# A change to a kernel

A Trainium2 kernel in raw Bass. Each change is traced through the code before it is run; then its result is given, and at the end why.

## The inputs

The reference program's inputs, by name, type and shape:

~~~text
x: float32 [8, 512, 256]
ctx_1024: float32 [8, 512, 256]
mask_BxSxS2_if1: int32 [8, 512, 512]
L0_ffn_gate_w: float32 [8, 256]
L0_ffn_gate_up_proj: float32 [8, 2048, 256]
L0_ffn_down_proj: float32 [8, 256, 1024]
L1_xattn_Wq: float32 [256, 256]
L1_xattn_bq: float32 [256]
L1_xattn_Wk: float32 [256, 256]
L1_xattn_bk: float32 [256]
L1_xattn_Wv: float32 [256, 256]
L1_xattn_bv: float32 [256]
L1_xattn_Wo: float32 [256, 256]
L1_xattn_bo: float32 [256]
L1_ffn_Wq: float32 [256, 512]
L1_ffn_Wkv: float32 [256, 1024]
L1_ffn_Ws: float32 [256, 8]
L1_ffn_Wo: float32 [8, 64, 256]
L1_ffn_bo: float32 [8, 256]
~~~

## The kernel

This version passes the check below. Parts that the changes do not touch are left out, as marked.

~~~python
from contextlib import ExitStack
import concourse.bass as bass
from concourse import mybir
ALU = mybir.AluOpType
ACT = mybir.ActivationFunctionType
AX = mybir.AxisListType
F32 = mybir.dt.float32
BF16 = mybir.dt.bfloat16
F32R = mybir.dt.float32r
I32 = mybir.dt.int32
U32 = mybir.dt.uint32
P = 128
B, S, D = 8, 512, 256
KC = D // P
TB = S // P
NT = B * TB
# ... lines 17 to 19 left out
XT = 2 * P
# ... lines 21 to 23 left out
HEADS, DK = 16, 16
G, HG = 4, 4
SH, SDK, STOP = 8, 64, 3
# ... lines 27 to 30 left out
    def sb(self, name, shape, dt=F32):
        return self.ctx.enter_context(self.nc.sbuf_tensor(f"{self.tag}_{name}", shape, dt))
# ... lines 33 to 37 left out
def constants(nc, ident, before, ones, iota8):
    with ExitStack() as ctx:
        m = Names(nc, ctx, "const")
        filled, done = m.sem("filled"), m.sem("done")
# ... lines 42 to 63 left out
def feature_attention(nc, io, x_in, ctxT_in, x, stats, ident, k_d, v_d):
    with ExitStack() as ctx:
        m = Names(nc, ctx, "fa")
        st6 = m.sb("st6", [P, NT, 6])
        mv = m.sb("mv", [P, NT, 2])
        std = m.sb("std", [P, NT])
        rstd = m.sb("rstd", [P, NT])
# ... lines 71 to 75 left out
        k1 = m.sb("k1", [P, KC, S])
# ... lines 77 to 215 left out
        def _(dve):
# ... lines 217 to 266 left out
            def add(b, par):
# ... lines 268 to 291 left out
    for w, part in blocks:
# ... lines 293 to 296 left out
    for w, part in blocks:
        last = pool.tensor_tensor(part[:, 1, :], w, part[:, 0, :].bitcast(F32), ALU.subtract)
    last.then_inc(w_ready, 1)
def route(nc, io, rows, outs, x, stats, ident, before, ones, iota8, xn, weight, place, tile_at, row_base, raw, parts, w_in, heads_done, w_ready):
    with ExitStack() as ctx:
        m = Names(nc, ctx, "rt")
        mv = m.sb("mv", [P, NT, 2])
        std, rstd, eps = m.sb("std", [P, NT]), m.sb("rstd", [P, NT]), m.sb("eps", [P, 1])
# ... lines 305 to 401 left out
        def _(act):
# ... lines 403 to 405 left out
            for t in range(NT):
# ... lines 407 to 410 left out
                if t >= 2 * TB and t % 2 == 0:
                    i = (t - 2 * TB) // 2
                    w, part = pieces[i]
# ... lines 414 to 429 left out
        def _(dve):
# ... lines 431 to 472 left out
            def low(i):
                dve.wait_ge(piece_ready if i < len(pieces) - 1 else heads_done, i + 1 if i < len(pieces) - 1 else 1)
                w, part = pieces[i]
                return dve.tensor_tensor(part[:, 1, :], w, part[:, 0, :].bitcast(F32), ALU.subtract)
# ... lines 477 to 524 left out
def experts(nc, io, rows, outs, ident, ones, tile_at, row_base, bias, flag, raw, parts, w_in, w_more, heads_done, w_ready, done_sems):
    with ExitStack() as ctx:
        m = Names(nc, ctx, "ex")
        gu_p, dn_p = parts
        H = XT // P
        xin = m.sb("xin", [P, H, D])
        xp = m.sb("xp", [P, 2, KC, XT], F32R)
# ... lines 532 to 546 left out
        x_in, xtp_ready, xh_ready, xl_ready, g_ready, s_ready, u_ready, h_ready, hh_ready, hl_ready, yp_ready, y_ready, stored = (
# ... lines 548 to 616 left out
        def _(act):
            def head():
                act.copy(xp[:, 0, :, :], xtp[:, :, :]).then_inc(xh_ready, 1)
# ... lines 620 to 652 left out
        def _(dve):
# ... lines 654 to 656 left out
            def low(n, q):
                dve.wait_ge(hh_ready, n)
                dve.tensor_tensor(hp[:, 1, 2 * q:2 * q + 2, :], h[:, 2 * q:2 * q + 2, :], hp[:, 0, 2 * q:2 * q + 2, :].bitcast(F32),
                                  ALU.subtract).then_inc(hl_ready, 1)
# ... lines 661 to 683 left out
def cross_attention(nc, io, outs, x, weight, place, ident, ones, bias, flag, q_d, k_d, v_d, weights, w_in, s_weights, s_wo):
    with ExitStack() as ctx:
        m = Names(nc, ctx, "ca")
        HALF, RM = P // 2, 3 * DK
# ... lines 688 to 694 left out
        st6, mv, rstd, wk1 = m.sb("st6", [P, TB, 6]), m.sb("mv", [P, TB, 2]), m.sb("rstd", [P, TB]), m.sb("wk1", [P, 5, TB])
        xn, xT = m.sb("xn", [P, TB, D]), m.sb("xT", [P, KC, S])
# ... lines 697 to 715 left out
        av, misc = m.ps("av", [P, S]), m.ps("misc", [P, S])
        set_up, set_late, bvb_ready = m.sem("set_up"), m.sem("set_late"), m.sem("bvb_ready")
        picked, ve_ready, wk_set = m.sem("picked"), m.sem("ve_ready"), m.sem("wk_set")
        gathered = [m.sem(f"gathered{i}") for i in range(2)]
        first_in, added, st_ready, mv_ready, rs_step = (m.sem(n) for n in ("first_in", "added", "st_ready", "mv_ready", "rs_step"))
# ... lines 721 to 725 left out
        stack_in = [m.sem(f"stack_in{g}") for g in range(G)]
# ... lines 727 to 730 left out
        misc_full, misc_free = m.sem("misc_full"), m.sem("misc_free")
        sw_in, swh_ready, swl_ready = m.sem("sw_in"), m.sem("swh_ready"), m.sem("swl_ready")
        block = ctx.enter_context(nc.Block())
        SETUP = 3 + 2 * G
        LOAD = 16 * 14
# ... lines 736 to 741 left out
        FIRST = [("xT0", 0, None), ("xT1", 0, None), ("rv", 0, None), ("q0", 0, None), ("q1", 0, None), ("bo", 0, 0), ("xT0", 1, 2), ("xT1", 1, 3),
# ... lines 743 to 752 left out
        def _(sp):
# ... lines 754 to 766 left out
            def load_k(g, b):
                for j in range(2):
                    for r in range(3):
                        lo = j * HALF + r * DK
                        sp.dma_start(k_stack[g][lo:lo + DK, :, :].bitcast(F32), rows_of(k_d, b, r // 2, j, g)).then_inc(stack_in[g], 16)
                    lo = j * HALF + RM
                    sp.dma_start(q_stack[g][lo:lo + 2, :, :].bitcast(F32),
                                 zrow[:, :].rearrange("p (a n) -> p a n", a=1).to_broadcast([2, HG // 2, S])).then_inc(stack_in[g], 16)
            def load_q(g, b):
                for j in range(2):
                    for r in range(3):
                        lo = j * HALF + r * DK
                        sp.dma_start(q_stack[g][lo:lo + DK, :, :].bitcast(F32), rows_of(q_d, b, r % 2, j, g)).then_inc(stack_in[g], 16)
# ... lines 780 to 789 left out
            sp.wait_ge(set_up, SETUP)
# ... lines 791 to 821 left out
            for g in range(G):
                sp.wait_ge(stack_in[g], (B + 1) * LOAD)
# ... lines 824 to 830 left out
        def _(pe):
            def bank_free(n):
                if not (isinstance(n, int) and n == 0):
                    pe.wait_ge(misc_free, n)
            def max_rows(n, a, par):
                bank_free(n)
                pe.wait_ge(max_done, a * RUNS + RUNS + 2)
                pe.transpose(misc[0:HG * TB, 0:P], negmax[:, par, :, :, :].rearrange("p j i t -> p (j i t)"), ident[:, :]).then_inc(misc_full, 1)
# ... lines 839 to 875 left out
            def score_a(g, b, s, a, masked):
                r, t, i, j = s // 2, s // HG, s % 2, 1 - s // 2 % 2
                rows = slice(j * HALF, (j + 1) * HALF)
                if s == 0:
                    pe.wait_ge(stack_in[g], b * LOAD + LOAD)
# ... lines 881 to 905 left out
            def all_units(masked):
# ... lines 907 to 916 left out
                with pe.Fori(0, B) as b:
                    for g in range(G):
                        u = b * G + g
                        for r in range(RUNS):
# ... lines 921 to 933 left out
                            for n, name in jobs_at(g, r):
                                job = b * nj + (nf + n)
# ... lines 936 to 946 left out
            pe.wait_ge(set_up, SETUP)
# ... lines 948 to 968 left out
        def _(act):
            def load_k(g):
                for j in range(2):
                    for r in range(3):
                        lo = j * HALF + r * DK
                        act.dma_start(k_stack[g][lo:lo + DK, :, :].bitcast(F32),
                                      k_d[r // 2 * D + g * HG * DK:r // 2 * D + (g + 1) * HG * DK, :].rearrange("(i j d) n -> j d i n", j=2, d=DK)[j]).then_inc(stack_in[g], 16)
                    lo = j * HALF + RM
                    act.dma_start(q_stack[g][lo:lo + 2, :, :].bitcast(F32),
                                  zrow[:, :].rearrange("p (a n) -> p a n", a=1).to_broadcast([2, HG // 2, S])).then_inc(stack_in[g], 16)
            def evacuate(n, name, b):
                c = int(name[-1]) if name != "m" else 0
                act.wait_ge(misc_full, n + 1)
                if name == "m":
                    act.copy(mfull[:, :], misc[0:HG * TB, 0:P]).then_inc(misc_free, 1)
                elif name[0] == "t":
                    act.copy(outT[:, c, :], misc[:, :]).then_inc(misc_free, 1)
                else:
                    act.copy(xT[:, c, :], misc[:, :]).then_inc(misc_free, 1)
            def take(u, n):
                act.wait_ge(av_done, u * TB + TB)
                act.wait_ge(misc_full, n)
                act.copy(avs[:, :], av[:, :]).then_inc(av_free, 1)
            for g in range(G):
                act.activation(q_stack[g][:, :, :].rearrange("p i (t n) -> p (i t) n", n=P),
                               ones[:, :].rearrange("p (a n) -> p a n", a=1).to_broadcast([P, 2 * TB, P]), ACT.Copy, scale=0.0).then_inc(set_up, 1)
            act.wait_ge(set_up, SETUP)
# ... lines 996 to 1022 left out
        def _(pool):
            def root(b):
                pool.wait_ge(mv_ready, b * TB + TB)
                pool.tensor_tensor(wk1[:, 2, :], mv[:, :, 1], wk1[:, 3, :], ALU.add).then_inc(ve_ready, 1)
                pool.wait_ge(ve_ready, b + 1)
                pool.tensor_tensor(wk1[:, 0, :], wk1[:, 2, :], wk1[:, 4, :], ALU.pow).then_inc(rs_step, 1)
            def split_q(c, n, b):
                pool.wait_ge(misc_free, n + 1)
# ... lines 1031 to 1035 left out
                pool.tensor_tensor(qp[:, 0, c, :].rearrange("p (t n) -> p t n", n=P), qf[:, c, :].rearrange("p (t n) -> p t n", n=P),
                                   ones[:, :].rearrange("p (a n) -> p a n", a=1).to_broadcast([P, TB, P]), ALU.mult).then_inc(q_head, 1)
                pool.wait_ge(q_head, b * KC + c + 1)
                pool.tensor_tensor(qp[:, 1, c, :], qf[:, c, :], qp[:, 0, c, :].bitcast(F32), ALU.subtract).then_inc(qp_ready, 1)
            def split_rows(n, g, a):
                pool.wait_ge(misc_free, n + 1)
                if not (isinstance(a, int) and a == 0):
                    pool.wait_ge(m_in, a * 64)
                pool.tensor_tensor(mrow[:, 0, :], mfull[:, :], ones[0:HG * TB, :], ALU.mult).then_inc(mh_ready, 1)
                pool.wait_ge(mh_ready, a + 1)
                pool.tensor_tensor(mrow[:, 1, :], mfull[:, :], mrow[:, 0, :].bitcast(F32), ALU.subtract).then_inc(ml_ready, 1)
# ... lines 1047 to 1053 left out
            def add_bias(b):
                pool.wait_ge(xn_ready, b * TB + TB)
                pool.tensor_tensor(x[:, bass.ds(b * TB, TB), :], x[:, bass.ds(b * TB, TB), :],
                                   bo[:, :].rearrange("p (a n) -> p a n", a=1).to_broadcast([P, TB, D]), ALU.add).then_inc(bo_added, 1)
# ... lines 1058 to 1100 left out
            for n in s_weights:
                pool.tensor_tensor(s_weights[n][:, 0, :, :].rearrange("p c (t n) -> p (c t) n", n=P), s_raw[n][:, :, :].rearrange("p c (t n) -> p (c t) n", n=P),
                                   ones[:, :].rearrange("p (a n) -> p a n", a=1).to_broadcast([P, KC * SH * SDK // P, P]), ALU.mult).then_inc(swh_ready, 1)
            for i, n in enumerate(s_weights):
                pool.wait_ge(swh_ready, i + 1)
                pool.tensor_tensor(s_weights[n][:, 1, :, :], s_raw[n][:, :, :], s_weights[n][:, 0, :, :].bitcast(F32), ALU.subtract).then_inc(swl_ready, 1)
            pool.wait_ge(swl_ready, 3)
        @block.vector
        def _(dve):
            def one(t):
                return slice(t, t + 1) if isinstance(t, int) else bass.ds(t, 1)
            def absorb(b, step, tiles, i, count):
                for tile in tiles:
                    t = b * TB + tile
                    if step < 2:
# ... lines 1116 to 1119 left out
                        dve.scalar_tensor_tensor(out=x[:, one(t), :], in0=got[i][:, tile, step, :], scalar=weight[:, step, one(t)],
                                                 in1=x[:, one(t), :], op0=ALU.mult, op1=ALU.add).then_inc(added if step else first_in, 1)
                    elif step == 2:
# ... lines 1123 to 1125 left out
                        dve.bn_stats(st6[:, tile, :], x[:, one(t), :]).then_inc(st_ready, 1)
                    else:
# ... lines 1128 to 1130 left out
                        dve.bn_aggr(mv[:, tile, :], st6[:, tile, :]).then_inc(mv_ready, 1)
            def deviation(b):
                y, z = wk1[:, 0, :], wk1[:, 1, :]
                dve.wait_ge(rs_step, b * 5 + 1)
                dve.tensor_tensor(z, y, y, ALU.mult).then_inc(rs_step, 1)
                dve.wait_ge(rs_step, b * 5 + 2)
                dve.tensor_tensor(z, wk1[:, 2, :], z, ALU.mult).then_inc(rs_step, 1)
                dve.wait_ge(rs_step, b * 5 + 3)
                dve.tensor_scalar(z, z, -0.5, 1.5, ALU.mult, ALU.add).then_inc(rs_step, 1)
                dve.wait_ge(rs_step, b * 5 + 4)
                dve.tensor_tensor(rstd[:, :], y, z, ALU.mult).then_inc(rs_step, 1)
            def normalise(b, mean_b, tiles=range(TB), last=False):
                for i in tiles:
                    t = mean_b * TB + i
                    dve.wait_ge(rs_step, B * 5 if last else b * 5 + 5)
                    dve.tensor_scalar(xn[:, i, :], x[:, one(t), :], mv[:, i, 0:1],
                                      rstd[:, i:i + 1], ALU.subtract, ALU.mult).then_inc(xn_ready, 1)
# ... lines 1148 to 1150 left out
            def evacuate(n, name, b, a, bx, bx_free=None):
                dve.wait_ge(misc_full, n + 1)
                c = int(name[-1]) if name[-1].isdigit() else 0
                if name == "bo":
                    dve.tensor_tensor(bo[:, :], misc[:, 0:D], bo[:, :], ALU.add).then_inc(misc_free, 1)
                elif name == "rv":
                    dve.tensor_scalar(rv[:, :], misc[:, :], 0.5 - S, None, ALU.is_gt).then_inc(misc_free, 1)
                elif name[0] == "q":
                    if not (isinstance(b, int) and b == 0):
                        dve.wait_ge(qp_ready, b * KC)
                    dve.scalar_tensor_tensor(out=qf[:, c, :], in0=misc[:, :], scalar=bq[:, c:c + 1], in1=rv[:, :],
                                             op0=ALU.add, op1=ALU.mult).then_inc(misc_free, 1)
                elif name[0] == "n":
# ... lines 1164 to 1166 left out
                    dve.tensor_tensor(on[:, :, (c - 1) % G * HG * DK:((c - 1) % G + 1) * HG * DK].rearrange("p t (h d) -> p t h d", d=DK),
                                      heads[:, :, :, 0:DK],
                                      rec[:, :, :].rearrange("p t (h a) -> p t h a", a=1).to_broadcast([P, TB, HG, DK]),
                                      ALU.mult).then_inc(misc_free, 1)
                else:
                    dve.wait_ge(bo_added, bx_free)
                    t = bx * TB + 2 * c
                    dve.tensor_tensor(x[:, bass.ds(t, 2), :], misc[:, :].rearrange("p (t n) -> p t n", t=2),
                                      x[:, bass.ds(t, 2), :], ALU.add).then_inc(misc_free, 1)
            dve.memset(tiny16[:, :], -1.0 / MASKED).then_inc(set_up, 1)
            dve.memset(wk1[:, 3, :], EPS).then_inc(wk_set, 1)
            dve.memset(wk1[:, 4, :], -0.5).then_inc(wk_set, 1)
            dve.tensor_copy(ident16[:, :], ident[:, :]).then_inc(set_up, 1)
            for g in range(G):
                dve.memset(k_stack[g][:, :, :].bitcast(F32), 1.0).then_inc(set_up, 1)
            dve.memset(zrow[:, :], 0.0).then_inc(set_up, 1)
# ... lines 1183 to 1215 left out
            def units(b, more):
# ... lines 1217 to 1220 left out
                for g in range(G):
                    u = b * G + g
                    for r in range(RUNS):
# ... lines 1224 to 1233 left out
                        if more and (g, r) == (3, 6):
                            deviation(b + AHEAD)
# ... lines 1236 to 1242 left out
            dve.wait_ge(misc_free, B * nj + nf + len(LAST))
def self_attention(nc, io, x, mv, rstd, ident, ones, iota8, xT_d, gT_d, weights, wo, bo3):
    with ExitStack() as ctx:
        m = Names(nc, ctx, "sa")
        C = SH // 2
        H = SDK
        sel2 = m.sb("sel2", [P, SH * H], F32R)
        gparts = m.sb("gparts", [P, S], F32R)
        identr = m.sb("identr", [P, P], F32R)
# ... lines 1252 to 1257 stand in the diff
        parts, mrow = m.sb("parts", [P, 2, P], F32R), m.sb("mrow", [4 * TB, P], F32R)
        gbias = m.sb("gbias", [P, S], F32R)
        pr = m.sb("pr", [P, TB, 2, S])
        acc = m.sb("acc", [P, 2, S])
        avs, sumS = m.sb("avs", [P, S]), m.sb("sumS", [P, S])
        rec, factor = m.sb("rec", [P, S]), m.sb("factor", [P, S])
# ... lines 1264 to 1270 stand in the diff
        hot = m.sb("hot", [P, STOP, NT, SH])
# ... lines 1272 to 1277 stand in the diff
        bo, boh, bol = spare[32:32 + SH, 0:D], spare[32:32 + SH, D:2 * D].bitcast(F32R), spare[32:32 + SH, 2 * D:3 * D].bitcast(F32R)
        xn = outT[:, :, :].rearrange("p (i c) s -> p i (c s)", i=2).rearrange("p i (t d) -> p i t d", d=D)
        xp = pr[:, :, :, :].bitcast(F32R).rearrange("p (i r) c s -> p i r c s", i=2)
        na = [m.ps(f"na{i}", [P, S]) for i in range(2)]
        st = [m.ps(f"st{i}", [P, 2, S]) for i in range(2)]
        av, misc = m.ps("av", [P, S]), m.ps("misc", [P, S])
        lg = av[:, 0:NT * SH].rearrange("p (t e) -> p t e", e=SH)
        set_up, sel_set, sel_in = m.sem("set_up"), m.sem("sel_set"), m.sem("sel_in")
        xT_in, gT_in = m.sem("xT_in"), m.sem("gT_in")
        head_ready = m.sem("head_ready")
        stack_in = [m.sem(f"stack_in{c}") for c in range(C)]
# ... lines 1289 to 1292 left out
        misc_full, misc_free = m.sem("misc_full"), m.sem("misc_free")
        out_done = m.sem("out_done")
        m_in, gb_in = m.sem("m_in"), m.sem("gb_in")
        st_ready, mv_ready, ve_ready, rs_step, wk_set = (m.sem(n) for n in ("st_ready", "mv_ready", "ve_ready", "rs_step", "wk_set"))
        xn_ready, turned, xt_ready, xh_ready, xl_ready = (m.sem(n) for n in ("xn_ready", "turned", "xt_ready", "xh_ready", "xl_ready"))
        lg_ready, sig_ready, step, gate_ready, gtp_ready, gs_ready = (
            m.sem(n) for n in ("lg_ready", "sig_ready", "step", "gate_ready", "gtp_ready", "gs_ready"))
        x_put, gs_put = [m.sem(f"x_put{i}") for i in range(2)], [m.sem(f"gs_put{i}") for i in range(2)]
        ws_in, bo_in, boh_ready, bol_ready, bo_put, bo3_set = (m.sem(n) for n in ("ws_in", "bo_in", "boh_ready", "bol_ready", "bo_put", "bo3_set"))
        block = ctx.enter_context(nc.Block())
        SETUP = 7 + 2 * C
        out = io["out"].rearrange("(t p) d -> p t d", p=P)
        SLOTS = 2 * TB
        LOAD = 16 * 13
        JOBS = []
        for g in range(C):
            JOBS += {0: [("q", 0, 1), ("k", 0, 3), ("sum", 0, 5), ("v2a", 0, 6), ("m", 0, 7), ("v2b", 0, 8), ("gate", 0, 10)],
                     1: [("q", 1, 1), ("k", 1, 3), ("sum", 1, 5), ("o0", 1, 6), ("m", 1, 7), ("o1", 1, 8), ("gate", 1, 10)],
                     2: [("q", 2, 1), ("k", 2, 3), ("sum", 2, 5), ("m", 2, 6), ("v0a", 2, 7), ("gate", 2, 9)],
                     3: [("q", 3, 1), ("k", 3, 3), ("sum", 3, 5), ("m", 3, 6), ("v0b", 3, 7), ("gate", 3, 9)]}[g]
# ... lines 1313 to 1320 stand in the diff
            return b * nj + (nf + next(n for n, j in enumerate(JOBS) if j[0] == name and j[1] == g))
        def jobs_at(g, p):
            return [j[0] for j in JOBS if j[1:] == (g, p)]
        def last_job(name):
            return B * nj + nf + LAST.index(name)
        @block.sync
        def _(sp):
            def load_x(n):
                sp.dma_start(xT[:, :, :, :].bitcast(F32), xT_d.rearrange("(r c p) n -> p r c n", r=2, p=P)[:, :, :, bass.ds(n, S)]).then_inc(xT_in, 16)
# ... lines 1330 to 1349 stand in the diff
            sp.wait_ge(set_up, SETUP)
            for i in range(2):
                sp.dma_start(sel2[i * SH:(i + 1) * SH, :].bitcast(F32), sel[:, :]).then_inc(sel_in, 16)
            sp.wait_ge(bo3_set, 1)
            sp.wait_ge(boh_ready, 1)
# ... lines 1355 to 1371 stand in the diff
            for i in range(2):
                sp.wait_ge(gs_put[i], 16 * (B // 2))
# ... lines 1374 to 1380 stand in the diff
                        load_x(after)
                        sp.wait_ge(misc_full, job(b, g, "gate") + 1)
                        load_gates(gparts, b, gT_in)
                    if g == 2:
                        sp.dma_start(out[:, bass.ds(((b + (B - 1)) % B) * TB, TB), :], x[:, bass.ds(((b + (B - 1)) % B) * TB, TB), :]).then_inc(out_done, 16)
                    if g == 1:
                        sp.wait_ge(misc_full, job(b, g, "o1") + 1)
                        load_gates(gbias, b, gb_in)
            sp.wait_ge(misc_free, last_job("o1") + 1)
# ... lines 1390 to 1392 left out
            for c in range(C):
                sp.wait_ge(stack_in[c], LOAD * (B + 1 if c < 3 else B))
            sp.wait_ge(xT_in, 16 * (B + 1))
# ... lines 1396 to 1399 left out
        def _(pe):
            def bank_free(n):
                if not (isinstance(n, int) and n == 0):
                    pe.wait_ge(misc_free, n)
            def max_rows(n, a, par):
                bank_free(n)
                pe.wait_ge(ml_ready, a + 1)
                pe.matmul(misc[:, 0:P], parts[:, par, :], identr[:, :], start=True, stop=True).then_inc(misc_full, 1)
            def project(n, name, c, b):
                bank_free(n)
                if name[0] == "v":
                    c0, lo = int(name[1]), "ab".index(name[2]) * 2
                    for t in range(2):
                        tok = (lo + t) * P
                        for i in range(KC):
                            for wr, xr in TERMS:
                                last = pe.matmul(misc[:, t * D:(t + 1) * D], xT[:, xr, i, tok:tok + P], weights["sWv"][:, wr, i, c0 * P:(c0 + 2) * P],
                                                 start=(i == 0 and (wr, xr) == TERMS[0]), stop=(i == KC - 1 and (wr, xr) == TERMS[-1]))
                else:
                    if name == "q" and isinstance(b, int):
                        pe.wait_ge(xl_ready, KC)
                    elif name == "q":
                        pe.wait_ge(xT_in, b * 16 + 16)
# ... lines 1423 to 1434 left out
            def gates(n, c):
                bank_free(n)
                pe.matmul(misc[:, :], sel2[:, c * P:(c + 1) * P], gparts[:, :], start=True, stop=True).then_inc(misc_full, 1)
# ... lines 1438 to 1447 left out
            def score_a(c, b, s, a):
                h, t = s // TB, s % TB
                if s == 0:
                    pe.wait_ge(stack_in[c], b * LOAD + LOAD)
                pe.wait_ge(max_done, a * SLOTS + (s + 1))
                pe.matmul(na[s % 2][:, :], q1[c][:, h, t * P:(t + 1) * P], k1[c][:, h, :], start=True, stop=False)
                pe.matmul(na[s % 2][:, :], q2[c][:, h, t * P:(t + 1) * P], k2[c][:, h, :], start=False, stop=True).then_inc(na_full, 1)
            def score_b(c, s, u):
# ... lines 1456 to 1460 left out
                last = pe.matmul(out, k2[c][:, h, t * P:(t + 1) * P], q2[c][:, h, :], start=False, stop=True)
                if h:
                    last.then_inc(st_full, 1)
            def values(c, t):
                for h in range(2):
                    last = pe.matmul(av[h * H:(h + 1) * H, :], vw[:, c, t, h * H:(h + 1) * H], pr[:, t, h, :],
# ... lines 1467 to 1483 left out
            def turn_gates(b):
# ... lines 1485 to 1489 left out
                for i in range(TB):
                    last = pe.transpose(st[b % 2][0:2 * SH, 0, i * P:(i + 1) * P], gate2[:, b * TB + i, :], ident[:, :])
                last.then_inc(gtp_ready, 1)
            for what in PE_ORDER:
                n = int(what[1])
                if what[0] == "t":
                    turn(n)
# ... lines 1497 to 1502 stand in the diff
                    for b in range(n * B // 2, (n + 1) * B // 2):
                        turn_gates(b)
# ... lines 1505 to 1512 stand in the diff
                values(C - 1, i)
            pe.wait_ge(gs_ready, B)
            pe.wait_ge(sel_in, 32)
            pe.wait_ge(bo_put, 16 * 3)
            def jobs(g, p, b):
                u = b * C + g
                for name in jobs_at(g, p):
                    n = job(b, g, name)
                    if name[0] == "m":
                        max_rows(n, u + 1, (g + 1) % 2)
                    elif name == "sum":
                        sums(n, u)
                    elif name == "gate":
# ... lines 1526 to 1528 left out
                    elif name[0] == "o":
# ... lines 1530 to 1558 left out
            for i in range(2):
                output(last_job(f"o{i}"), B, i)
        @block.scalar
        def _(act):
            def head(n, name, k, prev):
# ... lines 1564 to 1570 stand in the diff
                act.copy(vw[:, c0:c0 + 2, lo:lo + 2, :].rearrange("p c t n -> p t c n"),
                         misc[:, :].rearrange("p (t c n) -> p t c n", t=2, n=P)).then_inc(misc_free, 1)
            def sum_out(n, u):
                act.wait_ge(misc_full, n + 1)
                act.wait_ge(rec_ready, u * 2 + 2)
                act.copy(sumS[:, :], misc[:, :]).then_inc(misc_free, 1)
            def take(u):
                act.wait_ge(av_done, u * TB + 4)
                act.wait_ge(outT_ready, u + 1)
                act.copy(avs[:, :], av[:, :]).then_inc(av_free, 1)
            def m_out(n, c, a):
                act.wait_ge(misc_full, n + 1)
                if not (isinstance(a, int) and a == 0):
                    act.wait_ge(m_in, a * 32)
                act.copy(mrow[:, :], misc[0:4 * TB, 0:P]).then_inc(misc_free, 1)
                act.wait_ge(misc_free, n + 1)
                for r in range(2):
                    act.dma_start(q2[c][H + r:H + r + 1, :, :].bitcast(F32).rearrange("a h (t n) -> a (h t) n", n=P),
                                  mrow[r * 2 * TB:(r + 1) * 2 * TB, :].bitcast(F32)).then_inc(m_in, 16)
            def take_turned(b):
                for c in range(KC):
                    act.wait_ge(turned, b * KC + c + 1)
                    if c == 0 and b >= 2:
                        act.wait_ge(lg_ready, b - 1)
                        act.wait_ge(xl_ready, (b - 1) * KC)
                    act.copy(xt[b % 2][c], st[b % 2][:, c, :]).then_inc(xt_ready, 1)
                if b >= 3:
                    act.wait_ge(x_put[b % 2], 16 * ((b - 1) // 2))
                for c in range(KC):
# ... lines 1600 to 1606 stand in the diff
            act.copy(boh, bo).then_inc(boh_ready, 1)
            def take_logits(n):
                act.wait_ge(lg_ready, (n + 1) * B // 2)
                act.activation(sig[:, n * HALF:(n + 1) * HALF, :], lg[:, n * HALF:(n + 1) * HALF, :], ACT.Exp, scale=-1.0).then_inc(sig_ready, 1)
            for what in PE_ORDER:
                n = int(what[1])
                if what[0] == "t":
                    take_turned(n)
                elif what == "l3":
                    take_logits(0)
                elif what == "l7":
                    take_logits(1)
                elif what[0] == "j":
                    name = FIRST[n]
                    c = n // 2
# ... lines 1622 to 1630 stand in the diff
                        if b >= 2:
                            act.wait_ge(gs_put[b % 2], 16 * (b // 2))
                        act.copy(gs[:, b % 2, :], st[b % 2][0:2 * SH, 0, :]).then_inc(gs_ready, 1)
            act.wait_ge(x_put[0], 16 * (B // 2 - 1))
            act.wait_ge(x_put[1], 16 * (B // 2))
            def jobs(g, p, b):
                for name in jobs_at(g, p):
                    n = job(b, g, name)
                    if name == "sum":
                        sum_out(n, b * C + g)
                    elif name in "qk":
                        head(n, name, None, (stack_in[(g + 2) % C], b * LOAD + (2 * LOAD if g >= 2 else LOAD)))
                    elif name[0] == "v":
                        v_out(n, name)
                    elif name[0] == "m":
                        m_out(n, (g + 1) % C, b * C + g + 1)
            with act.Fori(0, B) as b:
                for g in range(C):
                    u = b * C + g
                    for r in range(TB):
# ... lines 1651 to 1653 left out
                        act.activation(pr[:, r, :, :], st[r % 2][:, :, :], ACT.Exp, scale=H ** -0.5).then_inc(exp_done, 1)
# ... lines 1655 to 1662 left out
        def _(pool):
            def gated(c, u):
                pool.wait_ge(factor_ready, u + 1)
                pool.wait_ge(av_free, u + 1)
                pool.tensor_tensor(outT[:, c, :], avs[:, :], factor[:, :], ALU.mult).then_inc(outT_ready, 1)
            def split_max(a, par):
                n = 2 * TB
                pool.wait_ge(max_done, a * SLOTS + (SLOTS + 2))
                pool.tensor_tensor(parts[:, par, 0:n], negmax[:, par, :, :].rearrange("p h t -> p (h t)"), ones[:, 0:n], ALU.mult).then_inc(mh_ready, 1)
# ... lines 1672 to 1691 stand in the diff
            pool.memset(sel2[:, :].bitcast(F32), 0.0).then_inc(set_up, 1)
            pool.memset(sel[:, :], 1.0).then_inc(sel_set, 1)
            pool.wait_ge(sel_set, 1)
            pool.affine_select(out=sel[:, :], in_=sel[:, :], compare_op=ALU.is_ge, fill=0.0,
                               base=0, pattern=[[1, SH * H]], channel_multiplier=-H).then_inc(sel_set, 1)
# ... lines 1697 to 1716 stand in the diff
            for i in range(2):
                pool.wait_ge(gs_put[i], 16 * (B // 2))
            for i in range(3):
                pool.memset(acc[:, :, i * P:(i + 1) * P] if i < 2 else acc[:, :, 2 * P:S], 1.0).then_inc(acc_done, 1)
            with pool.Fori(0, B) as b:
                for g in range(C):
                    u = b * C + g
                    split_max(u + 1, (g + 1) % 2)
                    pool.wait_ge(misc_full, job(b, g, "sum") + 1)
                    pool.wait_ge(exp_done, u * TB + 4)
                    pool.tensor_tensor(acc[:, :, :], pr[:, 0, :, :], pr[:, 1, :, :], ALU.add).then_inc(acc_done, 1)
                    for t in (2, 3):
                        pool.wait_ge(exp_done, u * TB + (t + 3))
                        pool.wait_ge(acc_done, u * 3 + (t + 2))
                        pool.tensor_tensor(acc[:, :, :], acc[:, :, :], pr[:, t, :, :], ALU.add).then_inc(acc_done, 1)
# ... lines 1732 to 1735 left out
        def _(dve):
            def maximum(par, s, a):
                dve.wait_ge(na_full, a * SLOTS + (s + 1))
                h, t = s // TB, s % TB
                if h == 0 and t == 0 and not (isinstance(a, int) and a < 2):
                    dve.wait_ge(ml_ready, a - 1)
# ... lines 1742 to 1748 stand in the diff
                dve.reciprocal(rec[:, half], sumS[:, half]).then_inc(rec_ready, 1)
            def gate(n, u):
                dve.wait_ge(misc_full, n + 1)
                dve.wait_ge(rec_ready, u * 2 + 4)
                dve.wait_ge(outT_ready, u + 1)
                dve.tensor_tensor(factor[:, :], misc[:, :], rec[:, :], ALU.mult).then_inc(factor_ready, 1)
                dve.wait_ge(factor_ready, u + 1)
                dve.memset(tick[:, :], 0.0).then_inc(misc_free, 1)
            def add(n, i, b):
                dve.wait_ge(misc_full, n + 1)
                t = b * TB + 2 * i
                tiles = x[:, t:t + 2, :] if isinstance(b, int) else x[:, bass.ds(t, 2), :]
                dve.tensor_tensor(tiles, misc[:, :].rearrange("p (t n) -> p t n", t=2), tiles, ALU.add).then_inc(misc_free, 1)
            dve.memset(wk1[:, 3, :], EPS).then_inc(wk_set, 1)
            dve.memset(wk1[:, 4, :], -0.5).then_inc(wk_set, 1)
# ... lines 1764 to 1767 left out
                dve.wait_ge(step, count[0])
            def statistics(b):
                for i in range(b * TB, (b + 1) * TB):
                    dve.bn_stats(st6[:, i, :], x[:, i, :]).then_inc(st_ready, 1)
# ... lines 1772 to 1794 stand in the diff
            dve.memset(gbias[:, :].bitcast(F32), 0.0).then_inc(set_up, 1)
            for i in range(2):
                dve.memset(negmax[:, i, 0, 0:1], 0.0).then_inc(max_done, 1)
                dve.memset(marks[:, i:i + 1], 0.0).then_inc(exp_done, 1)
# ... lines 1799 to 1802 left out
            heads = iota8[:, :].rearrange("p (a e) -> p a e", a=1).to_broadcast([P, HALF, SH])
            def choose(half):
                ts = slice(half * HALF, (half + 1) * HALF)
                dve.wait_ge(sig_ready, half + 1)
                then(dve.tensor_scalar(sig[:, ts, :], sig[:, ts, :], 1.0, None, ALU.add))
                then(dve.reciprocal(sig[:, ts, :], sig[:, ts, :]))
                for i in range(half * HALF, (half + 1) * HALF):
                    last = dve.max(top[:, i, :], sig[:, i, :])
                then(last)
                for i in range(half * HALF, (half + 1) * HALF):
# ... lines 1813 to 1815 left out
                if half == 0:
                    dve.wait_ge(bo_put, 16 * 3)
                    dve.wait_ge(sel_in, 32)
                for i in range(STOP):
                    ins = dve.tensor_tensor(hot3[half][:, i, :, :], top[:, ts, i:i + 1].to_broadcast([P, HALF, SH]), heads, ALU.is_equal)
                then(ins)
                then(dve.tensor_tensor(hot3[half][:, 0, :, :], hot3[half][:, 0, :, :], hot3[half][:, 1, :, :], ALU.add))
                then(dve.tensor_tensor(hot3[half][:, 0, :, :], hot3[half][:, 0, :, :], hot3[half][:, 2, :, :], ALU.add))
                then(dve.tensor_tensor(top[:, ts, :], sig[:, ts, :], hot3[half][:, 0, :, :], ALU.mult))
# ... lines 1825 to 1834 stand in the diff
                    for s in range(SLOTS):
                        maximum(n, s, n)
                elif what[0] == "c":
                    choose(n)
                elif FIRST[n] in "qk":
                    rest(n, FIRST[n], k)
                    k += 1
            def jobs(g, p, b):
                u = b * C + g
                for name in jobs_at(g, p):
                    n = job(b, g, name)
                    if name in "qk":
                        rest(n, name, u * 2 + (6 + "qk".index(name)))
                    elif name == "gate":
                        gate(n, u)
                    elif name[0] == "o":
                        add(n, int(name[1]), (b + (B - 1)) % B)
            with dve.Fori(0, B) as b:
                for g in range(C):
                    u = b * C + g
                    for r in range(TB):
                        jobs(g, 3 * r, b)
                        for s in (2 * r, 2 * r + 1):
                            maximum(g % 2, s, u + 2)
                            if r == 2:
                                reciprocal(job(b, g, "sum"), u, s - 2 * r)
# ... lines 1861 to 1865 left out
            for i in range(2):
                add(last_job(f"o{i}"), i, B - 1)
            dve.wait_ge(misc_free, last_job("o1") + 1)
def build(nc, io):
    with ExitStack() as ctx:
        m = Names(nc, ctx, "all")
        ident, before, ones = m.sb("ident", [P, P]), m.sb("before", [P, P]), m.sb("ones", [P, P])
# ... lines 1873 to 1875 left out
        mv, rstd = m.sb("mv", [P, NT, 2]), m.sb("rstd", [P, NT])
# ... lines 1877 to 1886 left out
        xT_d = nc.dram_tensor("normed_T", (2 * D, B * S), F32).ap()
# ... lines 1888 to 1939 left out
~~~

## The check

Each version is built for the chip and then run in the instruction-level simulator with its race detector on. The run must end, and the outputs must be finite and agree with the reference within bounds. A version can fail by a data race, a semaphore race, a deadlock, NaN or inf, wrong values, a read of memory that it has not written, or a refusal by the build. The simulator fills memory that was never written with NaN and refuses most reads of bytes that still belong to an earlier tile.

## Change 1, to the kernel above

~~~diff
--- before.py
+++ after.py
@@ -1252,6 +1252,8 @@
         xT = m.sb("xT", [P, 2, KC, S], F32R)
         part = {n: m.sb(n, [P, S], F32R) for n in ("qh", "ql", "kh", "kl")}
         q1, q2, k1, k2 = ([m.sb(f"{n}_{c}", [P, 2, S], F32R) for c in range(C)] for n in ("q1", "q2", "k1", "k2"))
+        part_b = {n: (q1 if n[0] == "q" else k1)[C - 1][:, "hl".index(n[1]), :] for n in part}
+        part = {n: part[n][:, :] for n in part}
         zrow = m.sb("zrow", [2, S])
         vw = m.sb("vw", [P, C, TB, P])
         negmax = m.sb("negmax", [P, 2, 2, TB])
@@ -1264,7 +1266,7 @@
         outT = m.sb("outT", [P, C, S])
         tick, tock = m.sb("tick", [P, 1]), m.sb("tock", [P, 1])
         ws = m.sb("ws", [P, KC, SH])
-        st6, wk1 = m.sb("st6", [P, NT, 6]), m.sb("wk1", [P, 5, TB])
+        st6 = m.sb("st6", [P, NT, 6])
         xt = [[avs[:, :], sumS[:, :]], [factor[:, :], rec[:, :]]]
         marks = m.sb("marks", [P, 4])
         sig, top, topi = m.sb("sig", [P, NT, SH]), m.sb("top", [P, NT, 8]), m.sb("topi", [P, NT, 8], U32)
@@ -1272,6 +1274,7 @@
         hot3 = [hot[:, :, :, :].rearrange("p j t e -> p (j t e)")[:, i * STOP * NT // 2 * SH:(i + 1) * STOP * NT // 2 * SH].rearrange("p (j t e) -> p j t e", j=STOP, e=SH)
                 for i in range(2)]
         gate2 = m.sb("gate2", [P, NT, 2 * SH])
+        wk1 = gate2[:, 0:5 * NT // (2 * SH), :].rearrange("p t e -> p (t e)").rearrange("p (a t) -> p a t", a=5)
         gs = acc[0:2 * SH, :, :].bitcast(F32R)
         spare = hot[:, :, :, :].rearrange("p j t e -> p (j t e)")
         sel = spare[0:SH, 0:SH * H]
@@ -1313,8 +1316,9 @@
         FIRST = ["q", "k"] * 3 + ["v0a", "v0b", "m"]
         LAST = ["sum", "gate", "o0", "o1"]
         TERMS = ((0, 0), (0, 1), (1, 0))
-        PE_ORDER = "t0 t1 l0 t2 l1 j0 t3 j1 l2 j2 t4 j3 l3 j4 t5 j5 l4 j6 t6 j7 l5 a0 t7 l6 j8 l7 g0 a1 g1".split()
-        DVE_ORDER = "s0 s1 n0 n1 s2 n2 s3 n3 j0 j1 s4 n4 j2 j3 s5 n5 j4 j5 s6 n6 s7 a0 n7 c0 a1 c1".split()
+        PE_ORDER = "t0 t1 l0 j0 l1 t2 j1 l2 t3 j2 l3 j3 t4 l4 j4 t5 l5 j5 t6 l6 a0 t7 l7 j6 j8 a1 j7 g0 g1".split()
+        DVE_ORDER = "n0 n1 s2 s3 s4 s5 s6 s7 d1 n2 j0 n3 j1 n4 j2 n5 j3 j4 n6 j5 n7 a0 c0 a1 c1".split()
+        GROUPS = ((0, 2), (2, B))
         HALF = NT // 2
         nj, nf = len(JOBS), len(FIRST)
         def job(b, g, name):
@@ -1330,20 +1334,16 @@
             def load_gates(dst, b, done):
                 sp.dma_start(dst[0:2 * SH, :].bitcast(F32), gT_d[0:2 * SH, bass.ds(b * S, S)]).then_inc(done, 16)
                 sp.dma_start(dst[2 * SH:3 * SH, :].bitcast(F32), gT_d[0:SH, bass.ds(b * S, S)]).then_inc(done, 16)
-            def stack(c, pairs):
+            def stack(c, pairs, src):
                 for dst, lo, name in pairs:
                     for h in range(2):
-                        sp.dma_start(dst[c][lo:lo + H, h, :].bitcast(F32), part[name][h * H:(h + 1) * H, :].bitcast(F32)).then_inc(stack_in[c], 16)
-            def load_stacks(c, nq):
+                        sp.dma_start(dst[c][lo:lo + H, h, :].bitcast(F32), src[name][h * H:(h + 1) * H, :].bitcast(F32)).then_inc(stack_in[c], 16)
+            def load_stacks(c, nq, src):
                 sp.wait_ge(misc_free, nq + 1)
-                stack(c, ((q1, 0, "qh"), (q1, H, "ql"), (q2, 0, "qh")))
+                stack(c, ((q1, 0, "qh"), (q1, H, "ql"), (q2, 0, "qh")), src)
                 sp.dma_start(q2[c][H:H + 2, :, :].bitcast(F32), zrow[:, :].rearrange("p (a n) -> p a n", a=1).to_broadcast([2, 2, S])).then_inc(stack_in[c], 16)
                 sp.wait_ge(misc_free, nq + 2)
-                stack(c, ((k1, 0, "kh"), (k1, H, "kh"), (k2, 0, "kl")))
-            def put_x(b):
-                sp.wait_ge(xl_ready, b * KC + KC)
-                src, done = (xp[:, b % 2, :, :, :], x_put[b % 2]) if b else (xT[:, :, :, :], xT_in)
-                sp.dma_start(xT_d.rearrange("(r c p) n -> p r c n", r=2, p=P)[:, :, :, b * S:(b + 1) * S], src.bitcast(F32)).then_inc(done, 16)
+                stack(c, ((k1, 0, "kh"), (k1, H, "kh"), (k2, 0, "kl")), src)
             sp.dma_start(ws[:, :, :], io["sWs"].rearrange("(c p) e -> p c e", p=P)).then_inc(ws_in, 16)
             sp.dma_start(bo, io["sbo"]).then_inc(bo_in, 16)
             sp.wait_ge(sel_set, 3)
@@ -1355,17 +1355,15 @@
             sp.wait_ge(bol_ready, 1)
             for lo, half in ((0, boh), (SH, boh), (2 * SH, bol)):
                 sp.dma_start(bo3[lo:lo + SH, :].bitcast(F32), half.bitcast(F32)).then_inc(bo_put, 16)
-            put_x(0)
-            put_x(1)
+            sp.wait_ge(xl_ready, KC)
+            sp.dma_start(xT_d.rearrange("(r c p) n -> p r c n", r=2, p=P)[:, :, :, 0:S], xT[:, :, :, :].bitcast(F32)).then_inc(xT_in, 16)
             for c in range(3):
-                load_stacks(c, 2 * c)
-                put_x(c + 2)
-            for b in range(5, B):
-                put_x(b)
+                load_stacks(c, 2 * c, part_b if c == 1 else part)
             for b in range(B):
                 sp.wait_ge(gs_ready, b + 1)
                 sp.dma_start(gT_d[0:2 * SH, b * S:(b + 1) * S], gs[:, b % 2, :].bitcast(F32)).then_inc(gs_put[b % 2], 16)
             sp.wait_ge(xT_in, 16)
+            sp.wait_ge(stack_in[1], LOAD)
             sp.wait_ge(bo_put, 16 * 3)
             sp.wait_ge(x_put[0], 16 * (B // 2 - 1))
             sp.wait_ge(x_put[1], 16 * (B // 2))
@@ -1374,7 +1372,7 @@
             with sp.Fori(0, B) as b:
                 for g in range(C):
                     u = b * C + g
-                    load_stacks((g + 3) % C, job(b, g, "q"))
+                    load_stacks((g + 3) % C, job(b, g, "q"), part)
                     if g == 0:
                         after = sp.snap(((b + 1) % B) * S)
                         sp.wait_ge(misc_full, job(b, g, "v2b") + 1)
@@ -1497,6 +1495,8 @@
                 elif what[0] == "l":
                     logits(n)
                 elif what[0] == "a":
+                    if n == 0:
+                        pe.wait_ge(set_up, SETUP)
                     for s in range(SLOTS):
                         score_a(n, 0, s, n)
                 elif what[0] == "g":
@@ -1505,8 +1505,6 @@
                 elif FIRST[n] == "m":
                     max_rows(n, 0, 0)
                 else:
-                    if n == 0:
-                        pe.wait_ge(set_up, SETUP)
                     project(n, FIRST[n], n // 2, 0)
             pe.wait_ge(sig_ready, 2)
             for i in range(TB - 1):
@@ -1564,7 +1562,7 @@
                 act.wait_ge(misc_full, n + 1)
                 if prev is not None:
                     act.wait_ge(*prev)
-                act.copy(part[name + "h"][:, :], misc[:, :]).then_inc(head_ready, 1)
+                act.copy((part_b if isinstance(n, int) and n in (2, 3) else part)[name + "h"], misc[:, :]).then_inc(head_ready, 1)
             def v_out(n, name):
                 c0, lo = int(name[1]), "ab".index(name[2]) * 2
                 act.wait_ge(misc_full, n + 1)
@@ -1600,7 +1598,7 @@
                     act.wait_ge(xt_ready, b * KC + c + 1)
                     act.copy(xp[:, b % 2, 0, c, :] if b else xT[:, 0, c, :], xt[b % 2][c]).then_inc(xh_ready, 1)
             wide = ones[H:P, :].rearrange("p (a n) -> p a n", a=1).to_broadcast([P - H, 2 * TB, P])
-            for c in range(2):
+            for c in range(C):
                 act.copy(k2[c][H:P, :, :].rearrange("p h (t n) -> p (h t) n", n=P), wide).then_inc(set_up, 1)
                 act.activation(q2[c][H:P, :, :].rearrange("p h (t n) -> p (h t) n", n=P), wide, ACT.Copy, scale=0.0).then_inc(set_up, 1)
             act.wait_ge(bo_in, 16)
@@ -1622,9 +1620,10 @@
                     if name == "m":
                         m_out(n, 0, 0)
                     elif name[0] == "v":
+                        act.wait_ge(set_up, SETUP)
                         v_out(n, name)
                     else:
-                        head(n, name, None, (stack_in[c - 1], LOAD) if c else None)
+                        head(n, name, None, (stack_in[0], LOAD) if c == 2 else None)
                 elif what[0] == "g":
                     for b in range(n * B // 2, (n + 1) * B // 2):
                         act.wait_ge(gtp_ready, b + 1)
@@ -1672,20 +1671,22 @@
                 pool.wait_ge(mh_ready, a + 1)
                 pool.tensor_tensor(parts[:, par, n:2 * n], negmax[:, par, :, :].rearrange("p h t -> p (h t)"), parts[:, par, 0:n].bitcast(F32),
                                    ALU.subtract).then_inc(ml_ready, 1)
-            def root(b):
-                pool.wait_ge(mv_ready, b * TB + TB)
-                pool.tensor_tensor(wk1[:, 2, :], mv[:, b * TB:(b + 1) * TB, 1], wk1[:, 3, :], ALU.add).then_inc(ve_ready, 1)
-                pool.wait_ge(ve_ready, b + 1)
-                pool.tensor_tensor(wk1[:, 0, :], wk1[:, 2, :], wk1[:, 4, :], ALU.pow).then_inc(rs_step, 1)
+            def root(group):
+                lo, hi = GROUPS[group][0] * TB, GROUPS[group][1] * TB
+                pool.wait_ge(mv_ready, hi)
+                pool.tensor_tensor(wk1[:, 2, lo:hi], mv[:, lo:hi, 1], wk1[:, 3, lo:hi], ALU.add).then_inc(ve_ready, 1)
+                pool.wait_ge(ve_ready, group + 1)
+                pool.tensor_tensor(wk1[:, 0, lo:hi], wk1[:, 2, lo:hi], wk1[:, 4, lo:hi], ALU.pow).then_inc(rs_step, 1)
             def low(b):
                 half = xp[:, b % 2, :, :, :] if b else xT[:, :, :, :]
                 for c in range(KC):
                     pool.wait_ge(xh_ready, b * KC + c + 1)
                     pool.tensor_tensor(half[:, 1, c, :], xt[b % 2][c], half[:, 0, c, :].bitcast(F32), ALU.subtract).then_inc(xl_ready, 1)
+                pool.wait_ge(xl_ready, b * KC + KC)
+                if b:
+                    pool.dma_start(xT_d.rearrange("(r c p) n -> p r c n", r=2, p=P)[:, :, :, b * S:(b + 1) * S], half.bitcast(F32)).then_inc(x_put[b % 2], 16)
             pool.wait_ge(wk_set, 2)
             root(0)
-            pool.wait_ge(rs_step, 5)
-            root(1)
             pool.memset(vw[:, :, :, :], 0.0).then_inc(set_up, 1)
             pool.memset(bo3[:, :].bitcast(F32), 0.0).then_inc(bo3_set, 1)
             pool.memset(parts[:, :, :].bitcast(F32), 0.0).then_inc(set_up, 1)
@@ -1697,20 +1698,15 @@
             pool.wait_ge(sel_set, 2)
             pool.affine_select(out=sel[:, :], in_=sel[:, :], compare_op=ALU.is_ge, fill=0.0,
                                base=H - 1, pattern=[[-1, SH * H]], channel_multiplier=H).then_inc(sel_set, 1)
-            for c in range(2, C):
-                pool.memset(k2[c][H:P, :, :].bitcast(F32), 1.0).then_inc(set_up, 1)
-                pool.memset(q2[c][H:P, :, :].bitcast(F32), 0.0).then_inc(set_up, 1)
             pool.wait_ge(boh_ready, 1)
             pool.tensor_tensor(bol, bo, boh.bitcast(F32), ALU.subtract).then_inc(bol_ready, 1)
             pool.wait_ge(bol_ready, 1)
-            for b in range(B):
-                if b >= 1 and b + 1 < B:
-                    pool.wait_ge(rs_step, b * 5 + 5)
-                    root(b + 1)
+            low(0)
+            root(1)
+            for b in range(1, B):
                 low(b)
-                if b == 6:
-                    pool.wait_ge(set_up, SETUP)
-                    split_max(0, 0)
+            pool.wait_ge(set_up, SETUP)
+            split_max(0, 0)
             pool.wait_ge(lg_ready, B)
             pool.wait_ge(xl_ready, B * KC)
             pool.memset(outT[:, :, :], 0.0).then_inc(outT_ready, 1)
@@ -1742,7 +1738,8 @@
                 dve.tensor_reduce(negmax[:, par, h, t:t + 1], na[s % 2][:, :], AX.X, ALU.max, negate=True).then_inc(max_done, 1)
             def rest(n, name, k):
                 dve.wait_ge(head_ready, k + 1)
-                dve.tensor_tensor(part[name + "l"][:, :], misc[:, :], part[name + "h"][:, :].bitcast(F32), ALU.subtract).then_inc(misc_free, 1)
+                p = part_b if isinstance(n, int) and n in (2, 3) else part
+                dve.tensor_tensor(p[name + "l"], misc[:, :], p[name + "h"].bitcast(F32), ALU.subtract).then_inc(misc_free, 1)
             def reciprocal(n, u, i):
                 dve.wait_ge(misc_free, n + 1)
                 half = slice(i * S // 2, (i + 1) * S // 2)
@@ -1772,23 +1769,26 @@
                 for i in range(b * TB, (b + 1) * TB):
                     dve.wait_ge(st_ready, i + 1)
                     dve.bn_aggr(mv[:, i, :], st6[:, i, :]).then_inc(mv_ready, 1)
+            def deviation(group):
+                lo, hi = GROUPS[group][0] * TB, GROUPS[group][1] * TB
+                y, z, k = wk1[:, 0, lo:hi], wk1[:, 1, lo:hi], group * 5
+                dve.wait_ge(rs_step, k + 1)
+                dve.tensor_tensor(z, y, y, ALU.mult).then_inc(rs_step, 1)
+                dve.wait_ge(rs_step, k + 2)
+                dve.tensor_tensor(z, wk1[:, 2, lo:hi], z, ALU.mult).then_inc(rs_step, 1)
+                dve.wait_ge(rs_step, k + 3)
+                dve.tensor_scalar(z, z, -0.5, 1.5, ALU.mult, ALU.add).then_inc(rs_step, 1)
+                dve.wait_ge(rs_step, k + 4)
+                dve.tensor_tensor(rstd[:, lo:hi], y, z, ALU.mult).then_inc(rs_step, 1)
+                dve.wait_ge(rs_step, k + 5)
             def normalise(b):
-                y, z = wk1[:, 0, :], wk1[:, 1, :]
-                dve.wait_ge(rs_step, b * 5 + 1)
-                dve.tensor_tensor(z, y, y, ALU.mult).then_inc(rs_step, 1)
-                dve.wait_ge(rs_step, b * 5 + 2)
-                dve.tensor_tensor(z, wk1[:, 2, :], z, ALU.mult).then_inc(rs_step, 1)
-                dve.wait_ge(rs_step, b * 5 + 3)
-                dve.tensor_scalar(z, z, -0.5, 1.5, ALU.mult, ALU.add).then_inc(rs_step, 1)
-                dve.wait_ge(rs_step, b * 5 + 4)
-                dve.tensor_tensor(rstd[:, b * TB:(b + 1) * TB], y, z, ALU.mult).then_inc(rs_step, 1)
-                dve.wait_ge(rs_step, b * 5 + 5)
                 if b >= 2:
                     dve.wait_ge(turned, b * KC - KC)
                 for i in range(TB):
                     n = b * TB + i
                     dve.tensor_scalar(xn[:, b % 2, i, :], x[:, n, :], mv[:, n, 0:1], rstd[:, n:n + 1], ALU.subtract, ALU.mult).then_inc(xn_ready, 1)
             statistics(0)
+            statistics(1)
             dve.memset(zrow[:, :], 0.0).then_inc(set_up, 1)
             dve.memset(gparts[:, :].bitcast(F32), 0.0).then_inc(set_up, 1)
             dve.tensor_copy(identr[:, :], ident[:, :]).then_inc(set_up, 1)
@@ -1825,10 +1825,13 @@
                 then(dve.tensor_copy(gate2[:, ts, 0:SH].bitcast(F32R), top[:, ts, :]))
                 dve.tensor_tensor(gate2[:, ts, SH:2 * SH].bitcast(F32R), top[:, ts, :], gate2[:, ts, 0:SH], ALU.subtract).then_inc(gate_ready, 1)
             k = 0
-            for what in DVE_ORDER[1:]:
+            deviation(0)
+            for what in DVE_ORDER:
                 n = int(what[1])
                 if what[0] == "s":
                     statistics(n)
+                elif what[0] == "d":
+                    deviation(n)
                 elif what[0] == "n":
                     normalise(n)
                 elif what[0] == "a":
~~~

### Trace

1. The hunks in order.
 - `part_b` maps qh/ql/kh/kl onto `q1[3][:,0/1,:]` and `k1[3][:,0/1,:]`, and `part` becomes access patterns.
 - `wk1` moves from its own buffer into the first 10 rows of `gate2` and becomes [P,5,32].
 - `PE_ORDER` and `DVE_ORDER` are rewritten, and `GROUPS` is added.
 - SP: `stack`/`load_stacks` take a source. `put_x` goes. Only block 0 of x is stored by SP. A wait `stack_in[1] >= LOAD` is added.
 - PE: the `set_up` wait moves from j0 to a0.
 - ACT: `head` picks its destination, the k2/q2 constants cover all four c, a `set_up` wait precedes `v_out`, and `prev` applies only for c == 2.
 - Pool: `root` works by group, `low` issues the x DMA, the memsets of k2/q2[2..3] go, and `split_max(0,0)` moves to the end.
 - DVE: `rest` picks its buffer, `deviation` is split from `normalise`, and `statistics(1)` moves early.

2. Does `wk1` fit in `gate2`? NT = 32 and 2*SH = 16, so rows 0..9 hold 160 elements, which is 5 x 32. `choose` overwrites rows of `gate2` only after `n7`. `deviation(1)` ends with `dve.wait_ge(rs_step, k + 5)` = 10, so every reader of wk1 has finished by then. Pool's `pow` is covered by `rs_step` 6. This closes.

3. Can `rs_step` be raised by both engines at once? Pool's `root(1)` stands after `low(0)`. `low(0)` needs `xh_ready` 1, from ACT, from the turn of block 0, from `normalise(0)`, which follows the wait `rs_step >= 5`. So values 1..5 precede 6. `root(0)` waits `mv_ready` 8, given by `statistics(0)` and `statistics(1)`. `root(1)` waits 32, and s2..s7 stand before d1 on DVE. Both are reachable.

4. SETUP = 7 + 8 = 15. The increments are ACT 2*4 = 8, Pool vw, parts, sel2 = 3, and DVE zrow, gparts, identr, gbias = 4. The total is 15. Moving the wait off j0 leaves `project` reading xT and weights. `vw` is protected by `act.wait_ge(set_up, SETUP)` before `v_out`.

5. Is `part_b` overwritten early? Jobs 2 and 3 write q1[3]/k1[3], and `load_stacks(1, 2, part_b)` reads them with 13 DMAs, LOAD = 208. The first writer of q1[3] afterwards is `load_stacks((0 + 3) % 4, ...)`, behind `sp.wait_ge(stack_in[1], LOAD)`. Job 4 rewrites `part` behind `(stack_in[0], LOAD)`. The dropped wait at c == 1 is not needed, since that job writes other bytes. The q2[2] constants on ACT precede its own heads, and SP's DMA to q2[2] waits for `misc_free` 5, which follows them.

6. The x stores: Pool issues block b's DMA after `pool.wait_ge(xl_ready, b * KC + KC)`. ACT rewrites `xp[:, b%2]` at b = 3 after `x_put[1] >= 16` (block 1), at b = 4 after `x_put[0] >= 16` (block 2), and at b = 7 after `x_put[1] >= 48` (blocks 1, 3, 5). The final counts are 3*16 on x_put[0] and 4*16 on x_put[1], matching `16 * (B // 2 - 1)` and `16 * (B // 2)`.

7. Now the new orders, first trips. PE runs t0 t1 l0 j0 l1 t2 j1. j1 needs `misc_free` 1, from DVE's j0, which stands after n2; n2 needs `turned` 2, from t0. n3 needs 4 (t1). n4 needs 6, and t2 precedes j1 on PE. n5 needs 8 (t3), which precedes j2. n6 needs 10 (t4); on DVE it follows j3 and j4. PE's j5 needs `misc_free` 5, from DVE's j4, standing before n6. n7 needs 12 (t5), which precedes j5. ACT's block 2 copy needs `lg_ready` 1, and l0 precedes t2. No cycle appears through j5. The bodies of `turn` and `logits` are left out.

8. The tail of the PE order is `a0 t7 l7 j6 j8 a1 j7 g0 g1`. What are these jobs? `FIRST = ["q", "k"] * 3 + ["v0a", "v0b", "m"]` gives index 6 = v0a, 7 = v0b, 8 = m. So "m" (8) is now issued before "v0b" (7). The old order had j6, j7, j8.

9. Does the semaphore arithmetic tolerate the swap? For j8, PE runs `max_rows(8, 0, 0)`, whose first act is `bank_free(8)`. Since 8 is an integer other than 0, that is `pe.wait_ge(misc_free, 8)`. Jobs 0..5 each add 1 through `rest`, making 6. Job 6 adds 1 through `v_out`, making 7. The eighth increment must come from another job in misc.

10. Who could give the eighth? ACT walks the same `PE_ORDER`: after j6 it meets j8, where `m_out` starts with `act.wait_ge(misc_full, n + 1)` = 9. Completed PE jobs 0..6 give `misc_full` 7. ACT therefore stops as well, before its own j7, whose `v_out` would be the source. PE reaches the j7 matmuls only after j8 and a1. DVE adds to `misc_free` in `rest`, `gate` and `add`; its remaining entries are a1, c0, c1, none of which is a job in misc. Its loop comes later and needs a1 and the logits first.

11. Could a hidden setup increment offset `misc_free` by one? `load_stacks(0, 0)` uses `misc_free >= 1` to mean that the q job has been read and ql written, and `m_out` waits `misc_free, n + 1` straight after its own copy. The final waits `last_job("o1") + 1` and the per-job numbering `b * nj + (nf + ...)` count exactly one per job from zero. An extra increment would make those waits meaningless, so 7 is the value after job 6.

12. Does the stall close for ever? PE waits for 8 at j8 and holds 7. ACT waits for `misc_full` 9 and sees 7. Pool can finish `split_max(0, 0)`, after which `ml_ready` is 1, but that is only PE's second wait. DVE's a1 waits for `na_full` from PE's a1, behind j8. SP waits for `gs_ready`, from ACT after g0. Nobody else can raise `misc_free`.

13. Weighing: the aliasing of wk1, part_b and the xp stores closed on printed lines, and the operands keep the engines and kinds they had. The finding is the j8/j7 swap against counters numbered by job index. It depends on no timing: every schedule reaches `misc_free` 7 with PE wanting 8. The forecast is that the run stops there, with PE and ACT waiting on each other, before any output is complete.

Verdict before the run: it deadlocks (chance of passing: 3 in 100).

### Result

The version deadlocked.

~~~text
DeadlockException: Deadlock detected!
simulate(): machine quiescent with 18 timeline(s) still parked — deadlock:
  core 0 I-10048: parked on SemWait { wait: SyncWait { sync_type: semaphore, id: 101, ant_name: Some("sa_misc_full"), wait_mode: sem_ge_imm, wait_value: Some(9), wait_reg: None }, receive_overhead_ns: 8 }
  core 0 I-10469: parked on SemWait { wait: SyncWait { sync_type: semaphore, id: 118, ant_name: Some("sa_gs_put0"), wait_mode: sem_ge_imm, wait_value: Some(64), wait_reg: None }, receive_overhead_ns: 8 }
  core 0 I-10895: parked on SemWait { wait: SyncWait { sync_type: semaphore, id: 244, ant_name: Some("sa_na_full"), wait_mode: sem_ge_imm, wait_value: Some(9), wait_reg: None }, receive_overhead_ns: 7 }
[cut]
~~~

## Trying a fix

Steps 8 to 10 and 12 found this fault. `sa_misc_full` 9 is ACT's `m_out(8, 0, 0)`; `sa_na_full` 9 is DVE's a1 behind PE's j8; `sa_gs_put0` 64 is Pool past `split_max`. PE's line is cut. Issuing j7 first supplies the eighth `misc_free`.

~~~diff
--- before.py
+++ after.py
@@ -1317,5 +1317,5 @@
         LAST = ["sum", "gate", "o0", "o1"]
         TERMS = ((0, 0), (0, 1), (1, 0))
-        PE_ORDER = "t0 t1 l0 j0 l1 t2 j1 l2 t3 j2 l3 j3 t4 l4 j4 t5 l5 j5 t6 l6 a0 t7 l7 j6 j8 a1 j7 g0 g1".split()
+        PE_ORDER = "t0 t1 l0 j0 l1 t2 j1 l2 t3 j2 l3 j3 t4 l4 j4 t5 l5 j5 t6 l6 a0 t7 l7 j6 j7 j8 a1 g0 g1".split()
         DVE_ORDER = "n0 n1 s2 s3 s4 s5 s6 s7 d1 n2 j0 n3 j1 n4 j2 n5 j3 j4 n6 j5 n7 a0 c0 a1 c1".split()
         GROUPS = ((0, 2), (2, B))
~~~

ACT's `v_out` for j7 now raises `misc_free` to 8, so j8 can run; its other wait, `ml_ready` 1, comes from Pool after t7 and a0, both earlier on PE. The maximum job still precedes a1, as in the passing kernel. DVE runs c0 before a1, which needs no j8. No count or buffer changes. The remaining risk is a race in the moved x stores, the aliases or the left-out bodies, which the stall would have hidden. Chance of passing: 85 in 100.

The patched version passed the check.

The run confirms that with j7 issued before j8 the program ends and passes; the patched version was not run on a chip. The patch cures the fault, since `misc_free` truly reaches 8 before j8. It gives up one part of the new order: `v0b` behind a1. The order `j6 j7 a1 j8`, with the numbering unchanged, is another likely mend and was not run. The other hunks passed only together.

## Why change 1 failed

The rule comes from the code: `bank_free(n)` and the waits for `n + 1` are computed from the job index, so a count named by job index needs the jobs issued in index order. Before the change j6, j7 and j8 stood in that order on the list that PE and ACT both walk. A chip would hang too (not run), since the Trainium skill lists unsatisfiable semaphore waits as a cause of hangs.

The trace in hindsight. The verdict was right, and steps 8 to 10 decided it. Step 10 is false in "its remaining entries are a1, c0, c1": DVE has `a0 c0 a1 c1`, so at the stall c0 is past and a1 and c1 remain. Step 13 is false in "the operands keep the engines and kinds they had": the k2/q2 constants for c 2 and 3 went from Pool to ACT, and the later x stores from SP to Pool, as step 1 records. Step 5 is false in "reads them with 13 DMAs": `load_stacks` issues 13 DMAs, but 12 of them read `part_b` and the thirteenth reads `zrow`; the wait for LOAD still covers all 12. Step 7 left the unseen bodies of `turn` and `logits` open; the first stop shows that the prefix through j6 runs, and the patched version runs to the end. Step 11 inferred that no extra increment exists; both runs fit that.

To carry over. When a change reorders a job list whose semaphore waits are computed from the job index, walk the new order with the counter in hand and check that each job finds its index already reached. If two jobs swap places, their indices must swap as well.
